# A change to a kernel

A Trainium2 kernel in raw Bass. Each change is traced through the code before it is run; then its result is given, and at the end why.

## The inputs

From the reference program:

~~~python
kernel_name = 'mk_adj_resnorm_d1_adj_r2_8797a3'
_drawn_inputs = setup_inputs
def setup_inputs(seed: int=0):
    np.random.seed(seed)
    _w = jnp.asarray
    def _rec_inputs():
        import jax
        import jax.numpy as jnp
        _gk = jax.random.key(seed)
        x = -0.0002928 + 1 * jax.random.normal(jax.random.fold_in(_gk, 1), (8, 1024, 128), jnp.float32)
        _w = (1.0 + jnp.arange(1024, dtype=jnp.float32)) ** (-0.5)
        _w = _w / _w.mean()
        _pij = jnp.clip(0.0078125 * _w[:, None] * _w[None, :], 0.0, 1.0)
        _a = jax.random.uniform(jax.random.fold_in(_gk, 2), (8, 1024, 1024)) < _pij
        _af = _a.astype(jnp.float32)
        adj = _af
        _nm = jnp.ones((8, 1024), dtype=bool)
        nodemask = jnp.where(_nm, 1.0, 0.0).astype(jnp.float32)
        return (x, adj, nodemask)
    x, adj, nodemask = _rec_inputs()
    def _L0_gnn_setup():
        import jax, jax.numpy as jnp
        import numpy as np
        B, N, C, L = (32, 512, 128, 4)
        def _gru_cell(m, h, w_ih, w_hh, b_ih, b_hh):
            gx = m @ w_ih.T + b_ih
            gh = h @ w_hh.T + b_hh
            xr, xz, xn = jnp.split(gx, 3, axis=-1)
            hr, hz, hn = jnp.split(gh, 3, axis=-1)
            r = jax.nn.sigmoid(xr + hr)
            z = jax.nn.sigmoid(xz + hz)
            n = jnp.tanh(xn + r * hn)
            return (1.0 - z) * n + z * h
        key = jax.random.key(seed)
        ks = jax.random.split(key, 8)
        x = jax.random.normal(ks[0], (B, N, C), dtype=jnp.float32)
        adj = jax.random.randint(ks[1], (B, N, N), 0, 2).astype(jnp.float32)
        mask = jnp.ones((B, N), dtype=jnp.float32)
        s = 1.0 / np.sqrt(C)
        weight = jax.random.uniform(ks[2], (L, C, C), minval=-s, maxval=s, dtype=jnp.float32)
        w_ih = jax.random.uniform(ks[3], (L, 3 * C, C), minval=-s, maxval=s, dtype=jnp.float32)
        w_hh = jax.random.uniform(ks[4], (L, 3 * C, C), minval=-s, maxval=s, dtype=jnp.float32)
        b_ih = jax.random.uniform(ks[5], (L, 3 * C), minval=-s, maxval=s, dtype=jnp.float32)
        b_hh = jax.random.uniform(ks[6], (L, 3 * C), minval=-s, maxval=s, dtype=jnp.float32)
        return {'x': x, 'adj': adj, 'mask': mask, 'weight': weight, 'w_ih': w_ih, 'w_hh': w_hh, 'b_ih': b_ih, 'b_hh': b_hh}
    _L0_gnn_all = _L0_gnn_setup()
    _L0_gnn_in = {k: v for k, v in _L0_gnn_all.items() if k in ('weight', 'w_ih', 'w_hh', 'b_ih', 'b_hh')}
    del _L0_gnn_all
    return {'x': x, 'adj': adj, 'nodemask': nodemask, 'L0_gnn_weight': _L0_gnn_in['weight'], 'L0_gnn_w_ih': _L0_gnn_in['w_ih'], 'L0_gnn_w_hh': _L0_gnn_in['w_hh'], 'L0_gnn_b_ih': _L0_gnn_in['b_ih'], 'L0_gnn_b_hh': _L0_gnn_in['b_hh']}
def setup_inputs(seed=0):
    import zlib
    import numpy as np
    out = dict(_drawn_inputs(seed))
    spreads = {}
    factors = {}
    for name, (base, spread) in spreads.items():
        noise = np.random.default_rng([zlib.crc32(name.encode()), seed]).standard_normal(out[name].shape)
        drawn = base * np.exp(spread * noise) if base else spread * noise
        out[name] = jnp.asarray(drawn.astype(out[name].dtype))
    for name, factor in factors.items():
        out[name] = (out[name] * factor).astype(out[name].dtype)
    return out
~~~

## The kernel

This version passes the check below. Parts that the changes do not touch are left out, as marked.

~~~python
from contextlib import ExitStack
import concourse.bass as bass
from concourse import mybir
F32 = mybir.dt.float32
F32R = mybir.dt.float32r
I32 = mybir.dt.int32
ALU = mybir.AluOpType
ACT = mybir.ActivationFunctionType
AX = mybir.AxisListType
P = 128
EPS = 1e-5
def gnn_kernel(nc, x, adj, nodemask, weight, w_ih, w_hh, b_ih, b_hh, out):
    B, N, C = x.shape
    L = weight.shape[0]
    NB = N // P
    H = N // 2
    HB = NB // 2
    G = 3
    PAIRS = B // 2
    STEPS = 2 * L
    HS = 2 * STEPS
    HS_IN = HS - 4
    LOWBITS = 0xFFF
    ctx = ExitStack()
    with ctx:
        def sb(name, shape, dt=F32):
            return ctx.enter_context(nc.sbuf_tensor(name, shape, dt))
        def sem(name):
            return ctx.enter_context(nc.semaphore(name))
        adj_hi = sb("adj_hi", [P, 2, NB, N], F32R)
# ... lines 31 to 33 left out
        nat_hi = sb("nat_hi", [P, 2, NB, C], F32R)
        nat_lo = sb("nat_lo", [P, 2, NB, C], F32R)
        hT = sb("hT", [P, 2, N])
# ... lines 37 to 40 left out
        work = sb("work", [P, 4, 2, H])
        r_sb, z_sb, t_sb, n_sb = (work[:, i] for i in range(4))
        wx_hi = sb("wx_hi", [P, L, G * C], F32R)
        wx_lo = sb("wx_lo", [P, L, G * C], F32R)
        wh_hi = sb("wh_hi", [P, L, G * C], F32R)
        wh_lo = sb("wh_lo", [P, L, G * C], F32R)
        ident = sb("ident", [P, P])
        ones = sb("ones", [P, P])
        rows = sb("rows", [P, 2, P])
        bias = sb("bias", [P, 2, L * G])
        bsum = sb("bsum", [P, L * G])
        mask = sb("mask", [P, B * NB])
        low = sb("low", [P, N], I32)
        lowf = sb("lowf", [P, 1])
        flag = sb("flag", [P, 1], I32)
# ... lines 56 to 60 left out
        p_S = [ctx.enter_context(nc.psum_tensor(f"p_S{h}", [P, H], F32)) for h in range(2)]
        p_r = ctx.enter_context(nc.psum_tensor("p_r", [P, H], F32))
        p_z = ctx.enter_context(nc.psum_tensor("p_z", [P, H], F32))
        p_hn = ctx.enter_context(nc.psum_tensor("p_hn", [P, H], F32))
        p_xn = ctx.enter_context(nc.psum_tensor("p_xn", [P, H], F32))
        p_tr = [ctx.enter_context(nc.psum_tensor(f"p_tr{h}", [P, HB, P], F32)) for h in range(2)]
        p_start = [[p_S[0], p_S[1], p_r, p_z], [p_hn, p_xn, p_tr[0], p_tr[1]]]
        def flat(t):
            return t[:, :] if len(t.shape) == 2 else t[:, :, :].rearrange("p a b -> p (a b)")
        w_nat = work[:, 0].rearrange("p a b -> p (a b)")[:, 0:L * C].rearrange("p (l d) -> p l d", l=L)
        wih_nat = work[:, 1:3].rearrange("p a b c -> p (a b c)")[:, 0:L * G * C].rearrange("p (q d) -> p q d", q=L * G)
        whh_nat = hT[:, :, :].rearrange("p a b -> p (a b)")[:, 0:L * G * C].rearrange("p (q d) -> p q d", q=L * G)
        wT = y[:, 0].rearrange("p a b -> p (a b)")[:, 0:L * C]
        wihT = y[:, 1].rearrange("p a b -> p (a b)")[:, 0:2 * G * C]
        ident_zero = sem("ident_zero")
        ident_made = sem("ident_made")
        rows_in = sem("rows_in")
        w_in = sem("w_in")
        start_tr = sem("start_tr")
        start_copied = sem("start_copied")
        start_joined = sem("start_joined")
        start_hi = sem("start_hi")
        start_lo = sem("start_lo")
        rows_tr = sem("rows_tr")
        rows_out = sem("rows_out")
        adj_loaded = [sem(f"adj_loaded{j}") for j in range(NB)]
        adj_ready = sem("adj_ready")
        adj_checked = sem("adj_checked")
        low_zero = sem("low_zero")
        x_loaded = [sem(f"x_loaded{s}") for s in range(2)]
        y_loaded = [sem(f"y_loaded{s}") for s in range(2)]
        out_stored = [sem(f"out_stored{s}") for s in range(2)]
        xnat_hi = sem("xnat_hi")
        xnat_lo = sem("xnat_lo")
# ... lines 95 to 97 left out
        s_done = sem("s_done")
# ... lines 99 to 104 left out
        r_act = sem("r_act")
# ... lines 106 to 122 left out
        y_normed = sem("y_normed")
        low_masked = sem("low_masked")
        low_red = sem("low_red")
        low_sum = sem("low_sum")
        flag_made = sem("flag_made")
# ... lines 128 to 144 left out
        CHAIN = 5
# ... lines 146 to 148 left out
        out_v = out.rearrange("b (j p) c -> b p j c", p=P)
        def pairs(eng, body):
            body(0, True, False)
            with eng.Fori(1, PAIRS - 1) as p:
                body(p, False, False)
            body(PAIRS - 1, False, True)
        def general(eng, body, stores=False):
            eng.wait_ge(flag_made, 1)
            with eng.If(eng.value_load(flag[0:1, 0:1], min_val=0, max_val=1) != 0):
                with eng.Fori(0, B) as b:
                    body(b)
                if stores:
                    eng.wait_ge(out_stored[1], 16 * (PAIRS + B))
        def half(h):
            return slice(h * H, (h + 1) * H)
        block = ctx.enter_context(nc.Block())
        @block.sync
        def _(sp):
            sp.dma_start(w_nat, weight.rearrange("l p d -> p l d")).then_inc(w_in, 16)
            sp.dma_start(wih_nat, w_ih.rearrange("l (q p) d -> p (l q) d", p=P)).then_inc(w_in, 16)
            sp.dma_start(whh_nat, w_hh.rearrange("l (q p) d -> p (l q) d", p=P)).then_inc(w_in, 16)
            sp.dma_start(rows[0:L * G, 0, :], b_ih.rearrange("l (q p) -> (l q) p", p=P)).then_inc(rows_in, 16)
            sp.dma_start(rows[L * G:2 * L * G, 0, :], b_hh.rearrange("l (q p) -> (l q) p", p=P)).then_inc(rows_in, 16)
            sp.dma_start(rows[0:B * NB, 1, :], nodemask.rearrange("b (j p) -> (b j) p", p=P)).then_inc(rows_in, 16)
            sp.dma_start(x_in[:, 0], x_v[0]).then_inc(x_loaded[0], 16)
            for j in range(NB):
                sp.dma_start(adj_in[:, j], adj_v[0, j]).then_inc(adj_loaded[j], 16)
            sp.dma_start(x_in[:, 1], x_v[1]).then_inc(x_loaded[1], 16)
            for j in range(NB):
                sp.wait_ge(adj_ready, j + 1)
                sp.wait_ge(adj_checked, j + 1)
                sp.dma_start(adj_in[:, j], adj_v[1, j]).then_inc(adj_loaded[j], 16)
            def next_adj(p, s):
                for j in range(NB):
                    sp.wait_ge(adj_checked, NB * (2 * p + 1 + s) + j + 1)
                    sp.wait_ge(adj_ready, NB * (2 * p + 1 + s) + j + 1)
                    sp.dma_start(adj_in[:, j], adj_v[2 * p + 2 + s, j]).then_inc(adj_loaded[j], 16)
            def store(p, s):
                sp.wait_ge(y_normed, 2 * p + s + 1)
                sp.dma_start(out_v[2 * p + s], y[:, s]).then_inc(out_stored[s], 16)
            def body(p, first, last):
                if first:
                    sp.wait_ge(start_joined, L)
                else:
                    store(p - 1, 1)
                for s in range(2):
                    if not first:
                        sp.wait_ge(out_stored[s], 16 * p)
                    sp.dma_start(y[:, s], x_v[2 * p + s]).then_inc(y_loaded[s], 16)
                if not last:
                    next_adj(p, 0)
                    for s in range(2):
                        sp.wait_ge(x_tr, 4 * p + 2 * s + 2)
                        sp.wait_ge(xnat_lo, 2 * p + s + 1)
                        sp.dma_start(x_in[:, s], x_v[2 * p + 2 + s]).then_inc(x_loaded[s], 16)
                    next_adj(p, 1)
                store(p, 0)
            pairs(sp, body)
            store(PAIRS - 1, 1)
            for s in range(2):
                sp.wait_ge(out_stored[s], 16 * PAIRS)
            def graph(b):
                sp.dma_start(adj_in[:, :, :], adj_v[b].rearrange("j p n -> p j n")).then_inc(g_loaded, 16)
                sp.dma_start(x_in[:, 0], x_v[b]).then_inc(g_loaded, 16)
                sp.wait_ge(out_stored[1], 16 * PAIRS + 16 * b)
                sp.dma_start(y[:, 0], x_v[b]).then_inc(g_loaded, 16)
                sp.wait_ge(g_normed, b + 1)
                sp.dma_start(out_v[b], y[:, 0]).then_inc(out_stored[1], 16)
            general(sp, graph, stores=True)
        @block.tensor
        def _(pe):
            pe.wait_ge(ident_made, 1)
            pe.wait_ge(w_in, 48)
            for l in range(L):
                pw, pi, ph, pj = p_start[l % 2]
                if l >= 2:
                    pe.wait_ge(start_lo, l - 1)
                nc.tensor.transpose(flat(pw)[:, 0:C], w_nat[:, l], ident[:, :])
                for q in range(G):
                    nc.tensor.transpose(flat(pi)[:, q * C:(q + 1) * C], wih_nat[:, G * l + q], ident[:, :])
                for q in range(G):
                    last = nc.tensor.transpose(flat(ph)[:, q * C:(q + 1) * C], whh_nat[:, G * l + q], ident[:, :])
                last.then_inc(start_tr, 1)
                pe.wait_ge(start_copied, l + 1)
                nc.tensor.matmul(flat(pj)[:, 0:G * C], wT[:, l * C:(l + 1) * C],
                                 wihT[:, (l % 2) * G * C:(l % 2 + 1) * G * C],
                                 start=True, stop=True).then_inc(start_joined, 1)
            pe.wait_ge(start_lo, L)
            pe.wait_ge(rows_in, 48)
            nc.tensor.transpose(p_r[:, 0:2 * L * G], rows[0:2 * L * G, 0, :], ident[0:2 * L * G, 0:2 * L * G])
            nc.tensor.transpose(p_z[:, 0:B * NB], rows[0:B * NB, 1, :], ident[0:B * NB, 0:B * NB]).then_inc(rows_tr, 1)
            pe.wait_ge(rows_out, 2)
            def transpose_x(p, s, first):
                pe.wait_ge(x_loaded[s], 16 * (p + 1))
                for h in range(2):
                    if not first:
                        pe.wait_ge(y_added, 4 * (p - 1) + 2 * s + h + 1)
                    elif s == 1:
                        pe.wait_ge(xT_done, h + 1)
                    for i in range(HB):
                        last = nc.tensor.transpose(p_tr[h][:, i, :], x_in[:, s, h * HB + i], ident[:, :])
                    last.then_inc(x_tr, 1)
            def transpose_h(p, g, h):
                pe.wait_ge(h_new, HS * p + 2 * g + h + 1)
                if g == STEPS - 1:
                    pass
                for i in range(HB):
                    n0 = h * H + i * P
                    last = nc.tensor.transpose(p_tr[h][:, i, :], hT[:, g % 2, n0:n0 + P], ident[:, :])
                last.then_inc(h_tr, 1)
            def aggregate(p, g):
                l, s = divmod(g, 2)
                if l == 0:
                    pe.wait_ge(xnat_lo, 2 * p + s + 1)
                else:
                    pe.wait_ge(nat_split, HS_IN * p + 2 * (g - 2) + 2)
                for h in range(2):
                    for j in range(NB):
                        if l == 0 and h == 0:
                            pe.wait_ge(adj_ready, NB * (2 * p + s) + j + 1)
                        for part in (nat_hi, nat_lo):
                            last = nc.tensor.matmul(p_S[h][:, :], part[:, s, j], adj_hi[:, s, j, half(h)],
                                                    start=(j == 0 and part is nat_hi),
                                                    stop=(j == NB - 1 and part is nat_lo))
                    last.then_inc(s_done, 1)
            def product(bank, w, l, q, v, start, stop):
                w_h, w_l = w
                v_h, v_l = v
                cols = slice(q * C, (q + 1) * C)
                nc.tensor.matmul(bank[:, :], w_h[:, l, cols], v_h, start=start, stop=False)
                nc.tensor.matmul(bank[:, :], w_h[:, l, cols], v_l, start=False, stop=False)
                return nc.tensor.matmul(bank[:, :], w_l[:, l, cols], v_h, start=False, stop=stop)
            def gates(p, g, h, first):
# ... lines 282 to 304 left out
                product(p_z, (wx_hi, wx_lo), l, 1, fed, False, True).then_inc(z_done, 1)
            def transpose_former(p, g, h, first):
                if g == 0:
                    if not first:
                        pe.wait_ge(xT_done, 4 * p + h + 1)
                        transpose_h(p - 1, STEPS - 1, h)
                else:
                    if g == 1:
                        pe.wait_ge(xT_done, 4 * p + 2 + h + 1)
                    else:
                        pe.wait_ge(nat_split, HS_IN * p + 2 * (g - 2) + h + 1)
                    transpose_h(p, g - 1, h)
            def body(p, first, last):
                for g in range(STEPS):
                    if g < 2:
                        transpose_x(p, g, first)
                    aggregate(p, g)
                    for h in range(2):
                        transpose_former(p, g, h, first)
                        gates(p, g, h, first)
            pairs(pe, body)
            for h in range(2):
                pe.wait_ge(y_added, 4 * (PAIRS - 1) + h + 1)
                transpose_h(PAIRS - 1, STEPS - 1, h)
            pe.wait_ge(low_red, 1)
            nc.tensor.matmul(p_r[:, 0:1], ones[:, :], lowf[:, 0:1], start=True, stop=True).then_inc(low_sum, 1)
            def graph(b):
                pe.wait_ge(g_loaded, 48 * b + 48)
                for h in range(2):
                    for i in range(HB):
                        last = nc.tensor.transpose(p_tr[h][:, i, :], x_in[:, 0, h * HB + i], ident[:, :])
                    last.then_inc(g_xtr, 1)
                for l in range(L):
                    if l:
                        pe.wait_ge(g_nat, (L - 1) * b + l)
                    for h in range(2):
                        for j in range(NB):
                            last = nc.tensor.matmul(p_S[h][:, :], x_in[:, 0, j], adj_in[:, j, half(h)],
                                                    start=(j == 0), stop=(j == NB - 1))
                        last.then_inc(g_s, 1)
                    for h in range(2):
                        m = 2 * L * b + 2 * l + h
                        if l == 0:
                            pe.wait_ge(g_xT, 2 * b + h + 1)
                        if l or h:
                            pe.wait_ge(g_dve, CHAIN * m)
                        pe.wait_ge(g_s_out, m + 1)
                        for bank, q, fed, state in ((p_r, 0, True, True), (p_z, 1, True, True),
                                                    (p_hn, 2, False, True), (p_xn, 2, True, False)):
                            terms = []
                            if fed:
                                terms += [(w, g_S[:, half(h)]) for w in (wx_hi, wx_lo)]
                            if state:
                                terms += [(w, hT[:, 0, half(h)]) for w in (wh_hi, wh_lo)]
                            for n, (w, v) in enumerate(terms):
                                last = nc.tensor.matmul(bank[:, :], w[:, l, q * C:(q + 1) * C].bitcast(F32), v,
                                                        start=(n == 0), stop=(n == len(terms) - 1))
                        last.then_inc(g_gates, 1)
                    pe.wait_ge(g_dve, CHAIN * (2 * L * b + 2 * l + 2))
                    for j in range(NB):
                        last = nc.tensor.transpose(p_tr[j // HB][:, j % HB, :], hT[:, 0, j * P:(j + 1) * P], ident[:, :])
                    last.then_inc(g_tr, 1)
            general(pe, graph)
        @block.scalar
        def _(act):
            def copy(dst, src):
                return nc.scalar.activation(dst, src, ACT.Copy)
            for l in range(L):
                pw, pi, ph, pj = p_start[l % 2]
                act.wait_ge(start_tr, l + 1)
                copy(wh_hi[:, l], flat(ph)[:, 0:G * C])
                act.wait_ge(start_joined, l + 1)
                copy(wx_hi[:, l], flat(pj)[:, 0:G * C]).then_inc(start_hi, 1)
            def take_adj(p, s, j):
                act.wait_ge(adj_loaded[j], 16 * (2 * p + s + 1))
                copy(adj_hi[:, s, j], adj_in[:, j]).then_inc(adj_ready, 1)
            def split_x(p, s, first):
                act.wait_ge(x_loaded[s], 16 * (p + 1))
                if not first:
                    act.wait_ge(s_done, HS * (p - 1) + 2 * (STEPS - 2 + s) + 2)
                copy(nat_hi[:, s], x_in[:, s]).then_inc(xnat_hi, 1)
            def take_xT(p, s):
                for h in range(2):
                    act.wait_ge(x_tr, 4 * p + 2 * s + h + 1)
                    copy(hT[:, s, half(h)], flat(p_tr[h]))
                    copy(hT_hi[:, s, half(h)], flat(p_tr[h])).then_inc(xT_hi, 1)
            def take_former(p, g, h):
                act.wait_ge(h_tr, HS * p + 2 * g + h + 1)
                copy(nat_hi[:, g % 2, h * HB:(h + 1) * HB], p_tr[h][:, :, :]).then_inc(nat_hi_made, 1)
            def gate(dst, bank, done, made, func, b, p, k):
                act.wait_ge(done, HS * p + k + 1)
                nc.scalar.activation(dst, bank, func, bias=b).then_inc(made, 1)
            def s_high(p, g, h):
                act.wait_ge(s_done, HS * p + 2 * g + h + 1)
                copy(S_hi[:, h], p_S[h][:, :]).then_inc(s_hi_made, 1)
            def h_high(p, g, h):
                act.wait_ge(h_new, HS * p + 2 * g + h + 1)
                copy(hT_hi[:, g % 2, half(h)], hT[:, g % 2, half(h)]).then_inc(h_hi_made, 1)
            def body(p, first, last):
                for g in range(STEPS):
                    l, s = divmod(g, 2)
                    blocks = {0: ((p, 1), ((), (3, 4), (5, 6), (7,))),
                              STEPS - 2: ((p + 1, 0), ((), (0,), (1,), (2, 3, 4))),
                              STEPS - 1: ((p + 1, 0), ((5,), (6,), (7,), ()))}
                    graph_of, places = blocks.get(g, (None, ((),) * 4))
                    if last and g:
                        places = ((),) * 4
                    def fill(n):
                        for j in places[n]:
                            take_adj(*graph_of, j)
                    if l == 0:
                        take_xT(p, s)
                    s_high(p, g, 0)
                    if 1 <= g <= STEPS - 2:
                        h_high(p, g - 1, 1)
                    if g == 0:
                        split_x(p, 1, first)
                    elif g == STEPS - 1 and not last:
                        split_x(p + 1, 0, False)
                    fill(0)
                    s_high(p, g, 1)
                    if 1 <= g <= STEPS - 2:
                        take_former(p, g - 1, 0)
                    fill(1)
                    for h in range(2):
                        k = 2 * g + h
                        gate(r_sb[:, h], p_r[:, :], r_done, r_act, ACT.Sigmoid, bsum[:, G * l:G * l + 1], p, k)
                        gate(z_sb[:, h], p_z[:, :], z_done, z_act, ACT.Sigmoid, bsum[:, G * l + 1:G * l + 2], p, k)
                        if h == 0 and 1 <= g <= STEPS - 2:
                            take_former(p, g - 1, 1)
                        gate(n_sb[:, h], t_sb[:, h], t_add, n_act, ACT.Tanh, bias[:, 0, G * l + 2:G * l + 3], p, k)
                        if h == 0:
                            fill(2)
                    if l < L - 1:
                        h_high(p, g, 0)
                    fill(3)
                    if g == STEPS - 1 and not last:
                        for j in range(3):
                            take_adj(p + 1, 1, j)
            split_x(0, 0, True)
            for j in range(NB):
                take_adj(0, 0, j)
            for j in range(3):
                take_adj(0, 1, j)
            act.wait_ge(rows_out, 2)
            pairs(act, body)
            def graph(b):
                for h in range(2):
                    act.wait_ge(g_xtr, 2 * b + h + 1)
                    copy(hT[:, 0, half(h)], flat(p_tr[h])).then_inc(g_xT, 1)
                for l in range(L):
                    for h in range(2):
                        act.wait_ge(g_s, 2 * L * b + 2 * l + h + 1)
                        copy(g_S[:, half(h)], p_S[h][:, :]).then_inc(g_s_out, 1)
                    for h in range(2):
                        m = 2 * L * b + 2 * l + h
                        act.wait_ge(g_gates, m + 1)
                        nc.scalar.activation(r_sb[:, 0], p_r[:, :], ACT.Sigmoid, bias=bsum[:, G * l:G * l + 1])
                        nc.scalar.activation(z_sb[:, 0], p_z[:, :], ACT.Sigmoid,
                                             bias=bsum[:, G * l + 1:G * l + 2]).then_inc(g_rz, 1)
                        act.wait_ge(g_dve, CHAIN * m + 2)
                        nc.scalar.activation(n_sb[:, 0], t_sb[:, 0], ACT.Tanh,
                                             bias=bias[:, 0, G * l + 2:G * l + 3]).then_inc(g_n, 1)
            general(act, graph)
        @block.vector
        def _(dve):
            def lo(dst, src, hi):
                return nc.vector.tensor_tensor(dst, src, hi.bitcast(F32), ALU.subtract)
            nc.vector.memset(ones[:, :], 1.0)
            nc.vector.memset(low[:, :], 0).then_inc(low_zero, 1)
            dve.wait_ge(low_zero, 1)
            for l in range(L):
                pw, pi, ph, pj = p_start[l % 2]
                dve.wait_ge(start_tr, l + 1)
                if l >= 2:
                    dve.wait_ge(start_joined, l - 1)
                nc.vector.tensor_copy(wT[:, l * C:(l + 1) * C], flat(pw)[:, 0:C])
                nc.vector.tensor_copy(wihT[:, (l % 2) * G * C:(l % 2 + 1) * G * C],
                                      flat(pi)[:, 0:G * C]).then_inc(start_copied, 1)
                dve.wait_ge(start_hi, l + 1)
                lo(wh_lo[:, l], flat(ph)[:, 0:G * C], wh_hi[:, l])
                lo(wx_lo[:, l], flat(pj)[:, 0:G * C], wx_hi[:, l]).then_inc(start_lo, 1)
            dve.wait_ge(rows_tr, 1)
            nc.vector.tensor_copy(bias[:, :, :].rearrange("p a b -> p (a b)"), p_r[:, 0:2 * L * G]).then_inc(rows_out, 1)
            nc.vector.tensor_copy(mask[:, :], p_z[:, 0:B * NB])
            dve.wait_ge(rows_out, 1)
            nc.vector.tensor_tensor(bsum[:, :], bias[:, 0], bias[:, 1], ALU.add).then_inc(rows_out, 1)
            def check_adj(p, s, j, first=False):
                dve.wait_ge(adj_loaded[j], 16 * (2 * p + s + 1))
                if not (first and s == 0 and j == 0):
                    dve.wait_ge(adj_checked, NB * (2 * p + s) + j)
                nc.vector.tensor_tensor(low[:, :], low[:, :], adj_in[:, j].bitcast(I32),
                                        ALU.bitwise_or).then_inc(adj_checked, 1)
            def split_x(p, s):
                dve.wait_ge(xnat_hi, 2 * p + s + 1)
                lo(nat_lo[:, s], x_in[:, s], nat_hi[:, s]).then_inc(xnat_lo, 1)
            def take_xT(p, s):
                for h in range(2):
                    dve.wait_ge(xT_hi, 4 * p + 2 * s + h + 1)
                    lo(hT_lo[:, s, half(h)], flat(p_tr[h]), hT_hi[:, s, half(h)]).then_inc(xT_done, 1)
            def take_former(p, g, h):
                dve.wait_ge(nat_hi_made, HS_IN * p + 2 * g + h + 1)
                lo(nat_lo[:, g % 2, h * HB:(h + 1) * HB], p_tr[h][:, :, :],
                   nat_hi[:, g % 2, h * HB:(h + 1) * HB]).then_inc(nat_split, 1)
# ... lines 509 to 523 left out
            def wait_stats(p, s, h):
                dve.wait_ge(y_stats, 4 * p + 2 * s + h + 1)
            def moments(s, h):
                for j in range(h * HB, (h + 1) * HB):
                    last = nc.vector.bn_aggr(mv[:, s, j], stats[:, j])
                if h == 1:
                    last.then_inc(y_aggr, 1)
            def variance_eps(p, s):
                dve.wait_ge(y_aggr, 2 * p + s + 1)
                nc.vector.tensor_scalar(vare[:, s], mv[:, s, :, 1], EPS, None, ALU.add).then_inc(var_eps, 1)
            def normalise(p, s):
                dve.wait_ge(rstd_made, 2 * p + s + 1)
                for j in range(NB):
                    last = nc.vector.tensor_scalar(y[:, s, j], y[:, s, j], mv[:, s, j, 0:1], rstd[:, s, j:j + 1],
                                                   ALU.subtract, ALU.mult)
                last.then_inc(y_normed, 1)
            def s_low(p, g, h):
                dve.wait_ge(s_hi_made, HS * p + 2 * g + h + 1)
                lo(S_lo[:, h], p_S[h][:, :], S_hi[:, h]).then_inc(s_split, 1)
            def new_state(p, g, h):
                dve.wait_ge(d_mul, HS * p + 2 * g + h + 1)
                nc.vector.tensor_tensor(hT[:, g % 2, half(h)], n_sb[:, h], t_sb[:, h], ALU.add).then_inc(h_new, 1)
            def h_low(p, g, h):
                dve.wait_ge(h_hi_made, HS_IN * p + 2 * g + h + 1)
                lo(hT_lo[:, g % 2, half(h)], hT[:, g % 2, half(h)], hT_hi[:, g % 2, half(h)]).then_inc(h_split, 1)
            def body(p, first, last):
                checks = [(p, 1, j) for j in range(NB)] + [(p + 1, 0, j) for j in range(NB) if not last]
                def fill(g):
                    if g and checks:
                        check_adj(*checks.pop(0))
                for g in range(STEPS):
# ... lines 555 to 557 left out
                        new_state(p, g - 1, 1)
                    elif not first:
                        new_state(p - 1, STEPS - 1, 1)
                    if l == 0:
                        take_xT(p, s)
                    s_low(p, g, 0)
                    if 1 <= g <= STEPS - 2:
                        h_low(p, g - 1, 1)
                    if g == 0:
                        split_x(p, 1)
# ... lines 568 to 571 left out
                    for h in range(2):
# ... lines 573 to 586 left out
                        dve.wait_ge(t_mul, HS * p + k + 1)
                        nc.vector.tensor_tensor(t_sb[:, h], p_xn[:, :], t_sb[:, h], ALU.add).then_inc(t_add, 1)
                        if h == 0:
                            if ended:
# ... lines 591 to 598 left out
                    if l < L - 1:
                        h_low(p, g, 0)
                    fill(g)
                    if g == 0 and not first:
                        normalise(p - 1, 1)
                    elif g == STEPS - 1:
                        normalise(p, 0)
            split_x(0, 0)
            for j in range(NB):
                check_adj(0, 0, j, True)
            pairs(dve, body)
            new_state(PAIRS - 1, STEPS - 1, 1)
            for h in range(2):
                residual(PAIRS - 1, 1, h)
                wait_stats(PAIRS - 1, 1, h)
                moments(1, h)
            variance_eps(PAIRS - 1, 1)
            normalise(PAIRS - 1, 1)
            dve.wait_ge(adj_checked, B * NB)
            nc.vector.tensor_scalar(low[:, :], low[:, :], LOWBITS, None, ALU.bitwise_and).then_inc(low_masked, 1)
            dve.wait_ge(low_masked, 1)
            nc.vector.tensor_reduce(lowf[:, :], low[:, :], AX.X, ALU.max).then_inc(low_red, 1)
            dve.wait_ge(low_sum, 1)
            nc.vector.tensor_scalar(flag[:, :], p_r[:, 0:1], 0.0, None, ALU.is_gt).then_inc(flag_made, 1)
            def graph(b):
                for l in range(L):
                    for h in range(2):
# ... lines 626 to 630 left out
                        dve.wait_ge(g_dve, CHAIN * m + 1)
                        nc.vector.tensor_tensor(t, p_xn[:, :], t, ALU.add).then_inc(g_dve, 1)
                        dve.wait_ge(g_n, m + 1)
                        nc.vector.tensor_tensor(t, hT[:, 0, half(h)], n, ALU.subtract).then_inc(g_dve, 1)
                        dve.wait_ge(g_dve, CHAIN * m + 3)
                        nc.vector.tensor_tensor(t, z, t, ALU.mult).then_inc(g_dve, 1)
# ... lines 637 to 667 left out
        def _(pool):
            nc.gpsimd.memset(ident[:, :], 0.0).then_inc(ident_zero, 1)
            pool.wait_ge(ident_zero, 1)
            nc.gpsimd.affine_select(out=ident[:, :], in_=ident[:, :], compare_op=ALU.not_equal, fill=1.0,
                                    base=0, pattern=[[-1, P]], channel_multiplier=1).then_inc(ident_made, 1)
            nc.gpsimd.memset(mhalf[:, :], -0.5)
            def inverse_deviation(p, s):
                pool.wait_ge(var_eps, 2 * p + s + 1)
                nc.gpsimd.tensor_tensor(rstd[:, s], vare[:, s], mhalf[:, :], ALU.pow).then_inc(rstd_made, 1)
            def body(p, first, last):
                for g in range(STEPS):
                    l, s = divmod(g, 2)
                    for h in range(2):
                        k = 2 * g + h
                        if h == 1 and g == 0 and not first:
                            inverse_deviation(p - 1, 1)
                        if h == 1 and g == STEPS - 1:
                            inverse_deviation(p, 0)
                        pool.wait_ge(n_act, HS * p + k + 1)
                        nc.gpsimd.tensor_tensor(t_sb[:, h], hT[:, s, half(h)], n_sb[:, h],
                                                ALU.subtract).then_inc(d_sub, 1)
                        pool.wait_ge(d_sub, HS * p + k + 1)
                        nc.gpsimd.tensor_tensor(t_sb[:, h], z_sb[:, h], t_sb[:, h],
                                                ALU.mult).then_inc(d_mul, 1)
            pairs(pool, body)
            inverse_deviation(PAIRS - 1, 1)
            def graph(b):
                pool.wait_ge(g_var, b + 1)
                nc.gpsimd.tensor_tensor(rstd[:, 0], vare[:, 0], mhalf[:, :], ALU.pow).then_inc(g_rstd, 1)
            general(pool, graph)
_INS = ['x', 'adj', 'nodemask', 'L0_gnn_weight', 'L0_gnn_w_ih', 'L0_gnn_w_hh', 'L0_gnn_b_ih', 'L0_gnn_b_hh']
def kernel(**inputs):
# ... lines 700 to 705 left out
    for name in _INS:
        a = _np.ascontiguousarray(inputs[name])
        arrays[f"in_{name}_dram"] = a
        args.append(nc.dram_tensor(f"in_{name}_dram", a.shape, _mybir.dt.from_np(a.dtype), kind="ExternalInput").ap())
    out = nc.dram_tensor("out_0_dram", inputs["x"].shape, _mybir.dt.float32, kind="ExternalOutput").ap()
# ... lines 711 to 714 left out
~~~

## The check

Each version is built for the chip and then run in the instruction-level simulator with its race detector on. The run must end, and the outputs must be finite and agree with the reference within bounds. A version can fail by a data race, a semaphore race, a deadlock, NaN or inf, wrong values, a read of memory that it has not written, or a refusal by the build. The simulator fills memory that was never written with NaN and refuses most reads of bytes that still belong to an earlier tile.

## Change 1, to the kernel above

~~~diff
--- before.py
+++ after.py
@@ -45,8 +45,8 @@
         wh_hi = sb("wh_hi", [P, L, G * C], F32R)
         wh_lo = sb("wh_lo", [P, L, G * C], F32R)
         ident = sb("ident", [P, P])
-        ones = sb("ones", [P, P])
-        rows = sb("rows", [P, 2, P])
+        ones = sb("ones", [P, 1])
+        act_scratch = sb("act_scratch", [P, 1])
         bias = sb("bias", [P, 2, L * G])
         bsum = sb("bsum", [P, L * G])
         mask = sb("mask", [P, B * NB])
@@ -64,18 +64,18 @@
         p_hn = ctx.enter_context(nc.psum_tensor("p_hn", [P, H], F32))
         p_xn = ctx.enter_context(nc.psum_tensor("p_xn", [P, H], F32))
         p_tr = [ctx.enter_context(nc.psum_tensor(f"p_tr{h}", [P, HB, P], F32)) for h in range(2)]
-        p_start = [[p_S[0], p_S[1], p_r, p_z], [p_hn, p_xn, p_tr[0], p_tr[1]]]
+        p_start = [(p_S[0], p_S[1], p_hn), (p_r, p_z, p_xn)]
         def flat(t):
-            return t[:, :] if len(t.shape) == 2 else t[:, :, :].rearrange("p a b -> p (a b)")
-        w_nat = work[:, 0].rearrange("p a b -> p (a b)")[:, 0:L * C].rearrange("p (l d) -> p l d", l=L)
-        wih_nat = work[:, 1:3].rearrange("p a b c -> p (a b c)")[:, 0:L * G * C].rearrange("p (q d) -> p q d", q=L * G)
-        whh_nat = hT[:, :, :].rearrange("p a b -> p (a b)")[:, 0:L * G * C].rearrange("p (q d) -> p q d", q=L * G)
-        wT = y[:, 0].rearrange("p a b -> p (a b)")[:, 0:L * C]
-        wihT = y[:, 1].rearrange("p a b -> p (a b)")[:, 0:2 * G * C]
+            return t[:, :, :].rearrange("p a b -> p (a b)")
+        places_start = [work[:, 0:2].rearrange("p a b c -> p (a b c)")[:, 0:N], hT[:, 1],
+                        y[:, 0].rearrange("p a b -> p (a b)"), y[:, 1].rearrange("p a b -> p (a b)")]
+        w_nat = [t[:, 0:(1 + 2 * G) * C].rearrange("p (q d) -> p q d", d=C) for t in places_start]
+        w_tr = work[:, 2].rearrange("p a b -> p (a b)")[:, 0:2 * (1 + G) * C].rearrange("p (l d) -> p l d", l=2)
+        bias_rows, mask_rows = (t[:, N - P:N] for t in places_start[0:2])
         ident_zero = sem("ident_zero")
         ident_made = sem("ident_made")
         rows_in = sem("rows_in")
-        w_in = sem("w_in")
+        w_in = [sem(f"w_in{l}") for l in range(L)]
         start_tr = sem("start_tr")
         start_copied = sem("start_copied")
         start_joined = sem("start_joined")
@@ -87,6 +87,7 @@
         adj_ready = sem("adj_ready")
         adj_checked = sem("adj_checked")
         low_zero = sem("low_zero")
+        ones_made = sem("ones_made")
         x_loaded = [sem(f"x_loaded{s}") for s in range(2)]
         y_loaded = [sem(f"y_loaded{s}") for s in range(2)]
         out_stored = [sem(f"out_stored{s}") for s in range(2)]
@@ -153,6 +154,7 @@
                 body(p, False, False)
             body(PAIRS - 1, False, True)
         def general(eng, body, stores=False):
+            eng.wait_ge(y_normed, B)
             eng.wait_ge(flag_made, 1)
             with eng.If(eng.value_load(flag[0:1, 0:1], min_val=0, max_val=1) != 0):
                 with eng.Fori(0, B) as b:
@@ -164,12 +166,15 @@
         block = ctx.enter_context(nc.Block())
         @block.sync
         def _(sp):
-            sp.dma_start(w_nat, weight.rearrange("l p d -> p l d")).then_inc(w_in, 16)
-            sp.dma_start(wih_nat, w_ih.rearrange("l (q p) d -> p (l q) d", p=P)).then_inc(w_in, 16)
-            sp.dma_start(whh_nat, w_hh.rearrange("l (q p) d -> p (l q) d", p=P)).then_inc(w_in, 16)
-            sp.dma_start(rows[0:L * G, 0, :], b_ih.rearrange("l (q p) -> (l q) p", p=P)).then_inc(rows_in, 16)
-            sp.dma_start(rows[L * G:2 * L * G, 0, :], b_hh.rearrange("l (q p) -> (l q) p", p=P)).then_inc(rows_in, 16)
-            sp.dma_start(rows[0:B * NB, 1, :], nodemask.rearrange("b (j p) -> (b j) p", p=P)).then_inc(rows_in, 16)
+            def load_layer(l):
+                sp.dma_start(w_nat[l][:, 0], weight[l]).then_inc(w_in[l], 16)
+                sp.dma_start(w_nat[l][:, 1:1 + G], w_ih[l].rearrange("(q p) d -> p q d", p=P)).then_inc(w_in[l], 16)
+                sp.dma_start(w_nat[l][:, 1 + G:], w_hh[l].rearrange("(q p) d -> p q d", p=P)).then_inc(w_in[l], 16)
+            for l in range(L):
+                load_layer(l)
+            sp.dma_start(bias_rows[0:L * G], b_ih.rearrange("l (q p) -> (l q) p", p=P)).then_inc(rows_in, 16)
+            sp.dma_start(bias_rows[L * G:2 * L * G], b_hh.rearrange("l (q p) -> (l q) p", p=P)).then_inc(rows_in, 16)
+            sp.dma_start(mask_rows[0:B * NB], nodemask.rearrange("b (j p) -> (b j) p", p=P)).then_inc(rows_in, 16)
             sp.dma_start(x_in[:, 0], x_v[0]).then_inc(x_loaded[0], 16)
             for j in range(NB):
                 sp.dma_start(adj_in[:, j], adj_v[0, j]).then_inc(adj_loaded[j], 16)
@@ -188,7 +193,7 @@
                 sp.dma_start(out_v[2 * p + s], y[:, s]).then_inc(out_stored[s], 16)
             def body(p, first, last):
                 if first:
-                    sp.wait_ge(start_joined, L)
+                    sp.wait_ge(start_tr, L)
                 else:
                     store(p - 1, 1)
                 for s in range(2):
@@ -218,26 +223,31 @@
         @block.tensor
         def _(pe):
             pe.wait_ge(ident_made, 1)
-            pe.wait_ge(w_in, 48)
-            for l in range(L):
-                pw, pi, ph, pj = p_start[l % 2]
+            def transpose_weights(l):
+                pi, ph, pj = p_start[l % 2]
+                pe.wait_ge(w_in[l], 48)
                 if l >= 2:
                     pe.wait_ge(start_lo, l - 1)
-                nc.tensor.transpose(flat(pw)[:, 0:C], w_nat[:, l], ident[:, :])
+                nc.tensor.transpose(ph[:, G * C:(G + 1) * C], w_nat[l][:, 0], ident[:, :])
                 for q in range(G):
-                    nc.tensor.transpose(flat(pi)[:, q * C:(q + 1) * C], wih_nat[:, G * l + q], ident[:, :])
+                    nc.tensor.transpose(pi[:, q * C:(q + 1) * C], w_nat[l][:, 1 + q], ident[:, :])
                 for q in range(G):
-                    last = nc.tensor.transpose(flat(ph)[:, q * C:(q + 1) * C], whh_nat[:, G * l + q], ident[:, :])
+                    last = nc.tensor.transpose(ph[:, q * C:(q + 1) * C], w_nat[l][:, 1 + G + q], ident[:, :])
                 last.then_inc(start_tr, 1)
+            def join_weights(l):
+                pi, ph, pj = p_start[l % 2]
                 pe.wait_ge(start_copied, l + 1)
-                nc.tensor.matmul(flat(pj)[:, 0:G * C], wT[:, l * C:(l + 1) * C],
-                                 wihT[:, (l % 2) * G * C:(l % 2 + 1) * G * C],
+                nc.tensor.matmul(pj[:, 0:G * C], w_tr[:, l % 2, 0:C], w_tr[:, l % 2, C:],
                                  start=True, stop=True).then_inc(start_joined, 1)
+            transpose_weights(0)
+            for l in range(L):
+                if l + 1 < L:
+                    transpose_weights(l + 1)
+                join_weights(l)
             pe.wait_ge(start_lo, L)
             pe.wait_ge(rows_in, 48)
-            nc.tensor.transpose(p_r[:, 0:2 * L * G], rows[0:2 * L * G, 0, :], ident[0:2 * L * G, 0:2 * L * G])
-            nc.tensor.transpose(p_z[:, 0:B * NB], rows[0:B * NB, 1, :], ident[0:B * NB, 0:B * NB]).then_inc(rows_tr, 1)
-            pe.wait_ge(rows_out, 2)
+            nc.tensor.transpose(p_hn[:, 0:2 * L * G], bias_rows[0:2 * L * G], ident[0:2 * L * G, 0:2 * L * G])
+            nc.tensor.transpose(p_xn[:, 0:B * NB], mask_rows[0:B * NB], ident[0:B * NB, 0:B * NB]).then_inc(rows_tr, 1)
             def transpose_x(p, s, first):
                 pe.wait_ge(x_loaded[s], 16 * (p + 1))
                 for h in range(2):
@@ -256,8 +266,20 @@
                     n0 = h * H + i * P
                     last = nc.tensor.transpose(p_tr[h][:, i, :], hT[:, g % 2, n0:n0 + P], ident[:, :])
                 last.then_inc(h_tr, 1)
-            def aggregate(p, g):
+            def aggregate(p, g, first):
                 l, s = divmod(g, 2)
+                if first and l == 0:
+                    pe.wait_ge(xnat_lo, s + 1)
+                    for j in range(NB):
+                        pe.wait_ge(adj_ready, NB * s + j + 1)
+                        for h in range(2):
+                            nc.tensor.matmul(p_S[h][:, :], nat_hi[:, s, j], adj_hi[:, s, j, half(h)],
+                                             start=(j == 0), stop=False)
+                            last = nc.tensor.matmul(p_S[h][:, :], nat_lo[:, s, j], adj_hi[:, s, j, half(h)],
+                                                    start=False, stop=(j == NB - 1))
+                            if j == NB - 1:
+                                last.then_inc(s_done, 1)
+                    return
                 if l == 0:
                     pe.wait_ge(xnat_lo, 2 * p + s + 1)
                 else:
@@ -318,16 +340,19 @@
                 for g in range(STEPS):
                     if g < 2:
                         transpose_x(p, g, first)
-                    aggregate(p, g)
+                    aggregate(p, g, first)
+                    if g == 0 and first:
+                        pe.wait_ge(rows_out, 2)
                     for h in range(2):
                         transpose_former(p, g, h, first)
                         gates(p, g, h, first)
             pairs(pe, body)
+            pe.wait_ge(low_red, 1)
+            pe.wait_ge(r_act, HS * PAIRS)
+            nc.tensor.matmul(p_r[0:1, 0:1], lowf[:, 0:1], ones[:, 0:1], start=True, stop=True).then_inc(low_sum, 1)
             for h in range(2):
                 pe.wait_ge(y_added, 4 * (PAIRS - 1) + h + 1)
                 transpose_h(PAIRS - 1, STEPS - 1, h)
-            pe.wait_ge(low_red, 1)
-            nc.tensor.matmul(p_r[:, 0:1], ones[:, :], lowf[:, 0:1], start=True, stop=True).then_inc(low_sum, 1)
             def graph(b):
                 pe.wait_ge(g_loaded, 48 * b + 48)
                 for h in range(2):
@@ -369,12 +394,16 @@
         def _(act):
             def copy(dst, src):
                 return nc.scalar.activation(dst, src, ACT.Copy)
+            act.wait_ge(ones_made, 1)
+            nc.scalar.activation(act_scratch[:, :], ones[:, :], ACT.Sigmoid)
+            def split_weights(l):
+                pi, ph, pj = p_start[l % 2]
+                act.wait_ge(start_tr, l + 1)
+                copy(wh_hi[:, l], ph[:, 0:G * C])
+                act.wait_ge(start_joined, l + 1)
+                copy(wx_hi[:, l], pj[:, 0:G * C]).then_inc(start_hi, 1)
             for l in range(L):
-                pw, pi, ph, pj = p_start[l % 2]
-                act.wait_ge(start_tr, l + 1)
-                copy(wh_hi[:, l], flat(ph)[:, 0:G * C])
-                act.wait_ge(start_joined, l + 1)
-                copy(wx_hi[:, l], flat(pj)[:, 0:G * C]).then_inc(start_hi, 1)
+                split_weights(l)
             def take_adj(p, s, j):
                 act.wait_ge(adj_loaded[j], 16 * (2 * p + s + 1))
                 copy(adj_hi[:, s, j], adj_in[:, j]).then_inc(adj_ready, 1)
@@ -403,7 +432,8 @@
             def body(p, first, last):
                 for g in range(STEPS):
                     l, s = divmod(g, 2)
-                    blocks = {0: ((p, 1), ((), (3, 4), (5, 6), (7,))),
+                    blocks = {0: ((p, 1), ((), (0, 1), (2, 3, 4), (5, 6, 7)) if first
+                                  else ((), (3, 4), (5, 6), (7,))),
                               STEPS - 2: ((p + 1, 0), ((), (0,), (1,), (2, 3, 4))),
                               STEPS - 1: ((p + 1, 0), ((5,), (6,), (7,), ()))}
                     graph_of, places = blocks.get(g, (None, ((),) * 4))
@@ -412,7 +442,7 @@
                     def fill(n):
                         for j in places[n]:
                             take_adj(*graph_of, j)
-                    if l == 0:
+                    if l == 0 and not (first and g == 0):
                         take_xT(p, s)
                     s_high(p, g, 0)
                     if 1 <= g <= STEPS - 2:
@@ -442,10 +472,9 @@
                         for j in range(3):
                             take_adj(p + 1, 1, j)
             split_x(0, 0, True)
+            take_xT(0, 0)
             for j in range(NB):
                 take_adj(0, 0, j)
-            for j in range(3):
-                take_adj(0, 1, j)
             act.wait_ge(rows_out, 2)
             pairs(act, body)
             def graph(b):
@@ -470,23 +499,29 @@
         def _(dve):
             def lo(dst, src, hi):
                 return nc.vector.tensor_tensor(dst, src, hi.bitcast(F32), ALU.subtract)
-            nc.vector.memset(ones[:, :], 1.0)
+            nc.vector.memset(ones[:, :], 1.0).then_inc(ones_made, 1)
             nc.vector.memset(low[:, :], 0).then_inc(low_zero, 1)
             dve.wait_ge(low_zero, 1)
-            for l in range(L):
-                pw, pi, ph, pj = p_start[l % 2]
+            def copy_weights(l):
+                pi, ph, pj = p_start[l % 2]
                 dve.wait_ge(start_tr, l + 1)
                 if l >= 2:
                     dve.wait_ge(start_joined, l - 1)
-                nc.vector.tensor_copy(wT[:, l * C:(l + 1) * C], flat(pw)[:, 0:C])
-                nc.vector.tensor_copy(wihT[:, (l % 2) * G * C:(l % 2 + 1) * G * C],
-                                      flat(pi)[:, 0:G * C]).then_inc(start_copied, 1)
+                nc.vector.tensor_copy(w_tr[:, l % 2, 0:C], ph[:, G * C:(G + 1) * C])
+                nc.vector.tensor_copy(w_tr[:, l % 2, C:], pi[:, 0:G * C]).then_inc(start_copied, 1)
+            copy_weights(0)
+            for l in range(L):
+                pi, ph, pj = p_start[l % 2]
+                if l == 0:
+                    copy_weights(1)
                 dve.wait_ge(start_hi, l + 1)
-                lo(wh_lo[:, l], flat(ph)[:, 0:G * C], wh_hi[:, l])
-                lo(wx_lo[:, l], flat(pj)[:, 0:G * C], wx_hi[:, l]).then_inc(start_lo, 1)
+                lo(wh_lo[:, l], ph[:, 0:G * C], wh_hi[:, l])
+                lo(wx_lo[:, l], pj[:, 0:G * C], wx_hi[:, l]).then_inc(start_lo, 1)
+                if l + 2 < L:
+                    copy_weights(l + 2)
             dve.wait_ge(rows_tr, 1)
-            nc.vector.tensor_copy(bias[:, :, :].rearrange("p a b -> p (a b)"), p_r[:, 0:2 * L * G]).then_inc(rows_out, 1)
-            nc.vector.tensor_copy(mask[:, :], p_z[:, 0:B * NB])
+            nc.vector.tensor_copy(bias[:, :, :].rearrange("p a b -> p (a b)"), p_hn[:, 0:2 * L * G]).then_inc(rows_out, 1)
+            nc.vector.tensor_copy(mask[:, :], p_xn[:, 0:B * NB])
             dve.wait_ge(rows_out, 1)
             nc.vector.tensor_tensor(bsum[:, :], bias[:, 0], bias[:, 1], ALU.add).then_inc(rows_out, 1)
             def check_adj(p, s, j, first=False):
@@ -546,6 +581,11 @@
             def h_low(p, g, h):
                 dve.wait_ge(h_hi_made, HS_IN * p + 2 * g + h + 1)
                 lo(hT_lo[:, g % 2, half(h)], hT[:, g % 2, half(h)], hT_hi[:, g % 2, half(h)]).then_inc(h_split, 1)
+            def mask_low():
+                dve.wait_ge(adj_checked, B * NB)
+                nc.vector.tensor_scalar(low[:, :], low[:, :], LOWBITS, None, ALU.bitwise_and).then_inc(low_masked, 1)
+                dve.wait_ge(low_masked, 1)
+                nc.vector.tensor_reduce(lowf[:, :], low[:, :], AX.X, ALU.max).then_inc(low_red, 1)
             def body(p, first, last):
                 checks = [(p, 1, j) for j in range(NB)] + [(p + 1, 0, j) for j in range(NB) if not last]
                 def fill(g):
@@ -558,9 +598,11 @@
                         new_state(p, g - 1, 1)
                     elif not first:
                         new_state(p - 1, STEPS - 1, 1)
-                    if l == 0:
+                    if l == 0 and not (first and g == 0):
                         take_xT(p, s)
                     s_low(p, g, 0)
+                    if g < 2 and not first:
+                        normalise(p - 1, g)
                     if 1 <= g <= STEPS - 2:
                         h_low(p, g - 1, 1)
                     if g == 0:
@@ -599,27 +641,23 @@
                     if l < L - 1:
                         h_low(p, g, 0)
                     fill(g)
-                    if g == 0 and not first:
-                        normalise(p - 1, 1)
-                    elif g == STEPS - 1:
-                        normalise(p, 0)
+                    if last and g == STEPS // 2:
+                        mask_low()
             split_x(0, 0)
+            take_xT(0, 0)
             for j in range(NB):
                 check_adj(0, 0, j, True)
             pairs(dve, body)
             new_state(PAIRS - 1, STEPS - 1, 1)
+            dve.wait_ge(low_sum, 1)
+            nc.vector.tensor_scalar(flag[0:1, :], p_r[0:1, 0:1], 0.0, None, ALU.is_gt).then_inc(flag_made, 1)
             for h in range(2):
                 residual(PAIRS - 1, 1, h)
                 wait_stats(PAIRS - 1, 1, h)
                 moments(1, h)
             variance_eps(PAIRS - 1, 1)
-            normalise(PAIRS - 1, 1)
-            dve.wait_ge(adj_checked, B * NB)
-            nc.vector.tensor_scalar(low[:, :], low[:, :], LOWBITS, None, ALU.bitwise_and).then_inc(low_masked, 1)
-            dve.wait_ge(low_masked, 1)
-            nc.vector.tensor_reduce(lowf[:, :], low[:, :], AX.X, ALU.max).then_inc(low_red, 1)
-            dve.wait_ge(low_sum, 1)
-            nc.vector.tensor_scalar(flag[:, :], p_r[:, 0:1], 0.0, None, ALU.is_gt).then_inc(flag_made, 1)
+            for s in range(2):
+                normalise(PAIRS - 1, s)
             def graph(b):
                 for l in range(L):
                     for h in range(2):
@@ -679,16 +717,16 @@
                     l, s = divmod(g, 2)
                     for h in range(2):
                         k = 2 * g + h
-                        if h == 1 and g == 0 and not first:
-                            inverse_deviation(p - 1, 1)
-                        if h == 1 and g == STEPS - 1:
-                            inverse_deviation(p, 0)
                         pool.wait_ge(n_act, HS * p + k + 1)
                         nc.gpsimd.tensor_tensor(t_sb[:, h], hT[:, s, half(h)], n_sb[:, h],
                                                 ALU.subtract).then_inc(d_sub, 1)
                         pool.wait_ge(d_sub, HS * p + k + 1)
                         nc.gpsimd.tensor_tensor(t_sb[:, h], z_sb[:, h], t_sb[:, h],
                                                 ALU.mult).then_inc(d_mul, 1)
+                    if g == 0 and not first:
+                        inverse_deviation(p - 1, 1)
+                    elif g == STEPS - 1:
+                        inverse_deviation(p, 0)
             pairs(pool, body)
             inverse_deviation(PAIRS - 1, 1)
             def graph(b):
~~~

### Trace

1. The hunks, in order (N=1024, C=128, NB=8, H=512, L=4, G=3, PAIRS=4, STEPS=8, HS=16).
- `ones` shrinks to [P,1]; `rows` goes; `act_scratch` [P,1] is new.
- `p_start` becomes triples (pi, ph, pj): (p_S0, p_S1, p_hn) and (p_r, p_z, p_xn). `w_nat[l]` lies in columns 0:896 of work[0:2], hT[:,1], y[:,0], y[:,1]; `w_tr` in work[:,2]; `bias_rows` and `mask_rows` in columns 896:1024 of the first two. `w_in` is one semaphore per layer.
- New semaphore `ones_made`.
- `general` waits `y_normed >= B`.
- SP: per-layer weight loads; first body waits `start_tr >= L`.
- PE: W transposed into `ph[:, 384:512]`; transposes run a layer ahead of joins; rows go to p_hn, p_xn; the `rows_out` wait moves; new first-pair `aggregate`; the flag matmul moves and writes `p_r[0:1,0:1]`.
- ACT: a dummy Sigmoid, `split_weights`, new `take_adj` places, an early `take_xT(0,0)`.
- DVE: `copy_weights`, `mask_low`, moved `normalise`, early `take_xT(0,0)`, earlier flag.
- Pool: `inverse_deviation` moves behind the h loop.

2. Layout. `w_nat` takes 7·128 = 896 columns and the rows the last 128, so they are disjoint. `work[:,0:2]` flattened has 2048 columns; 0:1024 is `work[:,0]`. `w_tr` needs 2·4·128 = 1024 columns, exactly `work[:,2]`. `w_in[l]` collects three DMAs, 48, matching `pe.wait_ge(w_in[l], 48)`. SBUF use shrinks. All new PE operands come from SBUF and all outputs lie in PSUM, at most 384 columns wide.

3. Start phase, bank ph for l=0. `ph` is `p_S[1]`, [128,512] fp32, 2048 bytes a partition: one bank. PE writes columns 384:512 (W) and 0:384 (w_hh), then `last.then_inc(start_tr, 1)` gives start_tr=1.
ACT: `act.wait_ge(start_tr, l + 1)` then `copy(wh_hi[:, l], ph[:, 0:G * C])`.
DVE: `dve.wait_ge(start_tr, l + 1)` then `tensor_copy(w_tr[:, l % 2, 0:C], ph[:, G * C:(G + 1) * C])`.
Does anything separate these two reads? ACT's only earlier wait is `ones_made`, raised before DVE's copy. DVE's earlier waits are `low_zero` and `start_tr`. ACT's copy carries no increment; the first ACT signal, `start_hi`, comes after `start_joined`, which itself follows `start_copied`. Both engines are released by the same increment and read the same bank on all four quadrants. Before the change DVE read `pw` and `pi` at this point and ACT read `ph`, three separate banks, and DVE touched `ph` only after `start_hi`. The Trainium skill, "PSUM — Partial Sum Buffer", states that two different engines on one bank × quadrant at once raise a collision error, a ScalarE read with a VectorE read included, also on disjoint columns, and that colliding readers mostly get wrong data. The pair is unordered on every schedule: a PSUM bank conflict, at the first weights.

4. The same pair for later layers. l=1, bank p_z: DVE's `copy_weights(1)` waits only start_tr≥2; ACT's read waits start_tr≥2 after its l=0 work. Unordered again. l=2 and l=3: DVE adds `start_joined >= l-1`, a PE signal, which says nothing of ACT. The fault recurs four times.

5. Can the start phase stall? PE order: T0, T1, J0, T2, J1, T3, J2, J3. DVE order: C0, C1, lo0, C2, lo1, C3, lo2, lo3. T2 needs start_lo≥1 (lo0, needing start_hi 1, needing J0, needing C0): met. J1 needs C1: met. T3 needs start_lo≥2; lo1 follows C2, which needs T2 and start_joined≥1: met. J2, J3 need C2, C3. No cycle. T2 overwrites p_S0 and p_S1 after start_lo 1, which follows DVE's reads and ACT's `start_hi`; J2 writes p_hn later still.

6. Aliases. y[:,0], y[:,1] hold layers 2 and 3, read only by transposes; `sp.wait_ge(start_tr, L)` precedes the y loads. `mask_rows` and layer 1 lie in hT[:,1], first written by ACT's `take_xT(0,1)` after x_tr≥3; those transposes follow the row transposes on PE, whose matmuls complete in program order per the Trainium skill, "TensorE: Matmul & The Clock Gate". `bias_rows` in `r_sb` is overwritten after `r_done`, later on PE. Both are closed by those waits.

7. Rows and first aggregate. `pe.wait_ge(start_lo, L)` precedes the writes to p_hn, p_xn and p_S. DVE reads p_hn and p_xn after `rows_tr`; `pe.wait_ge(rows_out, 2)` stands before the first `gates`. The two open groups write p_S[0] and p_S[1], separate banks, each with its own start at j=0. `s_done` rises twice at j=7, the count of the old path. For g=1 the waits are adj_ready≥9..16; ACT at g=0 takes j=0,1 then 2,3,4 then 5,6,7 in order, giving 9 to 16. SP's second-graph loads need adj_ready and adj_checked ≥ j+1, given before the bodies. The lines of `gates` are left out, so the reuse of p_S there is not traced.

8. Moved `normalise`. Pool raises rstd_made: (0,0) at p=0 g=7 gives 1, (0,1) at p=1 g=0 gives 2. DVE's `normalise(0,0)` at p=1 g=0 needs 1, `normalise(0,1)` at g=1 needs 2; y_normed counts 1, 2 as `store` expects. SP: body 0 ends with `store(0,0)`, waiting y_normed≥1. Does DVE need SP before that point? x_in for pair 1 and both `next_adj` calls precede the store; `next_adj(0,1)` waits adj_ready 17..24, given at g=6,7 of pair 0. Does a check stall DVE? 16 checks over g=1..7 need left-out `fill` calls; not traced. y loads for pair 1 follow the stores, and `residual` is partly left out. The printed lines show no cycle. At the tail `normalise(3,0)`, `normalise(3,1)` bring y_normed to 8 = B.

9. Flag. `mask_low` at g=4 of the last pair waits adj_checked≥64, all DVE's own; whether eight checks are issued by then depends on the left-out `fill` calls. The matmul `lowf.T @ ones` is [1,1] over 128 partitions of non-negative values, a valid sum. `pe.wait_ge(r_act, HS * PAIRS)` = 64 orders it after ACT's last read of p_r; DVE reads after `low_sum`. `ones` is written before `low_red` on DVE, and ACT's read waits `ones_made`.

10. Weighing. The printed lines show one certain fault: ACT and DVE read bank `ph` together after `start_tr`, first at l=0, with no semaphore between them. It comes before anything in the main loop. A possible stall in `mask_low` or around `residual` rests on unseen lines and would come later. The forecast is a PSUM bank conflict, reported as a data race.

Verdict before the run: it fails with a data race (chance of passing: 14 in 100).

### Result

The version failed with a data race.

~~~text
PsumBankConflict: PSUM bank conflict (core 0): Activation READ(p_S1) and the earlier DVE READ(p_S1) both use PSUM bank 1, partitions 0-31, and nothing orders them: the earlier instruction is DVE instruction #3 and engine Activation is only synchronized with DVE instructions through #1.
Prior Instruction I-4180 : DVE TensorCopy wait:S[start_tr]>=1 out=[dt.float32@work_set+2048:[[4096, 128], [1, 128]]] in=[dt.float32@p_S1_set+384:[[512, 128], [1, 128]]] 
Current Instruction I-3264 : ACT Activation wait:S[start_tr]>=1 out=[dt.float32r@wh_hi_set:[[1536, 128], [1, 384]]] in=[dt.float32@p_S1_set:[[512, 128], [1, 384]], 0, 1, 0] func=ActivationFunctionType.Copy 
~~~

## Trying a fix

Steps 3 and 4 found this: Activation's copy into `wh_hi` and DVE's copy into `work_set` both read `p_S1` after `start_tr` >= 1, at columns 0 and 384. W needs a bank ACT never reads there; `pi` has columns 384:512 free, for every layer.

~~~diff
--- before.py
+++ after.py
@@ -229,5 +229,5 @@
                 if l >= 2:
                     pe.wait_ge(start_lo, l - 1)
-                nc.tensor.transpose(ph[:, G * C:(G + 1) * C], w_nat[l][:, 0], ident[:, :])
+                nc.tensor.transpose(pi[:, G * C:(G + 1) * C], w_nat[l][:, 0], ident[:, :])
                 for q in range(G):
                     nc.tensor.transpose(pi[:, q * C:(q + 1) * C], w_nat[l][:, 1 + q], ident[:, :])
@@ -508,5 +508,5 @@
                 if l >= 2:
                     dve.wait_ge(start_joined, l - 1)
-                nc.vector.tensor_copy(w_tr[:, l % 2, 0:C], ph[:, G * C:(G + 1) * C])
+                nc.vector.tensor_copy(w_tr[:, l % 2, 0:C], pi[:, G * C:(G + 1) * C])
                 nc.vector.tensor_copy(w_tr[:, l % 2, C:], pi[:, 0:G * C]).then_inc(start_copied, 1)
             copy_weights(0)
~~~

After `start_tr` DVE reads only `pi` and ACT only `ph`; DVE reaches `ph` and `pj` behind `start_hi`. The four blocks fill `pi` to 512 columns, exactly one bank. T2 and T3 reuse `pi` behind `start_lo`, which follows DVE's copies. No wait or count changes. A second fault in the left-out `gates`, `fill` or `residual` lines could still appear, but the printed main-loop counts close, so passing is likely. Chance of passing: 82 in 100.

The patched version passed the check.

The run confirms that moving W's transpose and DVE's copy to `pi` clears the conflict and exposes no second fault; the patched version was not run on a chip. This cures the fault: ACT and DVE no longer share a bank there. No wait is added and no overlap or part of the change is given up. Columns 384:512 of `pj` would also do: ACT reads `pj` after `start_joined`, which follows `start_copied`.

## Why change 1 failed

The rule comes from the Trainium skill, "PSUM — Partial Sum Buffer": two engines on one bank × quadrant at the same time collide, two reads on disjoint columns included. A chip would be harmed if the reads overlap: status 1004 and mostly wrong data.

The trace in hindsight. Step 3 decided it, naming the reported pair, bank and semaphore. Step 2 is false in "at most 384 columns wide": the new first-pair matmuls write `p_S[h][:, :]`, 512 columns, still one bank. Step 4's repeats for l = 1 to 3 hold by the code but were not reported; the patch removes them too. Its "recurs four times" is miscounted: the fault stands four times in all, at l = 0 and in three repeats. Steps 7, 8 and 9 rested in part on left-out lines. The patched version keeps the moved `normalise`, `mask_low` and first-pair `aggregate` unchanged, so the stalls doubted in steps 8 to 10 do not occur in the simulator.

To carry over. When a change packs a further result into spare columns of a PSUM tensor, list which engines read or write that bank after each semaphore. ScalarE and VectorE released by the same increment can collide in one quadrant of it even on disjoint columns, so one must wait for the other or use another bank or other quadrants.
